# Transformer layer with self-attention, gated cross-attention and entmax-routed feed-forward block

A Trainium2 kernel in raw Bass, and a series of changes to it. Each change is traced through the code, then its result is given.

The kernel takes eight batches of 512 rows by 256 features through one layer, and each batch iteration is cut into 64 ticks. While the self-attention of one batch fills the ticks, the first layer norm and the projections of a later batch and the dense stages of an earlier one are placed at fixed ticks, the dense units in the order of `PLAN`. Five engine programs run side by side: the sync engine issues transfers, TensorE multiplies, ScalarE and VectorE read PSUM, and GpSimd computes powers and elementwise products. All order between them comes from hand-placed semaphores, many of whose wait values `At.times` computes from the batch number. The two banks of `y_ps` pass from unit to unit through `y_full` and `y_taken`, while `x_ps` has its own counters such as `t1_taken`, `z2_taken` and `qk_taken`.

## The inputs

The reference program's inputs, by name, type and shape:

~~~text
x: float32 [8, 512, 256]
ctx_1024: float32 [8, 64, 256]
L0_attn_Wq: float32 [256, 256]
L0_attn_bq: float32 [256]
L0_attn_Wk: float32 [256, 256]
L0_attn_bk: float32 [256]
L0_attn_Wv: float32 [256, 256]
L0_attn_bv: float32 [256]
L0_attn_Wo: float32 [256, 256]
L0_xattn_ln_gamma: float32 [256]
L0_xattn_ln_beta: float32 [256]
L0_xattn_w_q: float32 [256, 1024]
L0_xattn_w_kv: float32 [256, 2048]
L0_xattn_w_out: float32 [1024, 256]
L0_xattn_b_out: float32 [256]
L0_xattn_gate: float32 [1]
L0_ffn_proj: float32 [256, 16]
L0_ffn_C1: float32 [16, 128]
L0_ffn_Win1: float32 [257, 128]
L0_ffn_Wout1: float32 [1024, 128]
L0_ffn_C2: float32 [16, 128]
L0_ffn_Win2: float32 [1025, 128]
L0_ffn_Wout2: float32 [256, 128]
~~~

## The kernel

This version passes the check below. Parts that the changes do not touch are left out, as marked.

~~~python
from contextlib import ExitStack
import numpy as np
import concourse.bass as bass
from concourse import mybir
from concourse.alu_op_type import AluOpType as ALU
ACT = mybir.ActivationFunctionType
AX = mybir.AxisListType.X
F32 = mybir.dt.float32
F32R = mybir.dt.float32r
P = 128
B, N, D = 8, 512, 256
H = 16
DH = D // H
SK = 64
XD = 64
INNER = H * XD
R = 128
O = 1024
E = 16
KT = D // P
TT = N // P
CH = 4
HC = H // CH
PAIRS = H // 2
TICKS = CH * TT * HC
VW = 32
EPS = 1e-5
NEG = -4e9
S_PROD = 3 * DH
S_MASK = S_PROD + 2
S_ALL = S_MASK + 2
S_TICK = [[20 + 7 * q + 3 * n for n in range(2)] for q in range(TT)]
T_TICK = [[t + 6 for t in S_TICK[q]] for q in range(TT)]
O_TICK = [T_TICK[q][1] + 2 for q in range(TT)]
X1_TICK = (10, 12)
QK_TICK = (15, 17, 19, 21)
FFN_TICK = 13
_UNITS = ([(t, "V", t) for t in range(2)] + [(1 + q, "OT", q) for q in range(TT)]
          + [(6 + k, "ON", k) for k in range(KT)] + [(9 + n, "WO", n) for n in range(2)]
          + [(8, "AT", 0), (9, "G", 0), (10, "G", 1)] + [(FFN_TICK, "H", m) for m in range(O // P)]
          + [(FFN_TICK + 2, "Y", n) for n in range(2)] + [(17 + k, "X2", k) for k in range(KT)]
          + [(S_TICK[q][n], "S", 2 * q + n) for q in range(TT) for n in range(2)]
          + [(T_TICK[q][n], "T", 2 * q + n) for q in range(TT) for n in range(2)]
          + [(O_TICK[q], "O", q) for q in range(TT)]
          + [(58 + k, "X3", k) for k in range(KT)] + [(61, "Z1", 0)])
PLAN = sorted(_UNITS, key=lambda u: u[0])
FFN_END = ("AT", "G", "H", "Y")
PLAN_FIRST = [u for u in PLAN if u[1] not in FFN_END]
PLAN_LAST = [u for u in PLAN if u[1] != "V"]
PLAN_END = [u for u in PLAN if u[1] in FFN_END]
TICK = {(kind, i): t for t, kind, i in PLAN}
SU_W, SU_O1, SU_O2, SU_BIAS, SU_V, SU_CTX, SU_PAIR = 0, 8, 10, 11, 12, 14, 16
PAIR_UNITS = 11
SETUP_UNITS = SU_PAIR + PAIRS * PAIR_UNITS
MAX_UNITS = HC * TT + 1
EN = 38
EN_VAR, EN_DELTA = 5, EN - 3
CONSTS = 45
class At:
    def __init__(self, reg, off):
        self.reg, self.off = reg, off
    def __add__(self, n):
        return At(self.reg, self.off + n)
    def times(self, k, c):
        return self.off * k + c if self.reg is None else self.reg * k + (self.off * k + c)
    def row(self):
        return bass.ds(self.times(1, 0), 1)
def wait(eng, sem, value):
    if not (isinstance(value, int) and value <= 0):
        eng.wait_ge(sem, value)
def wait_apart(eng, passed, sem, value):
    if not (isinstance(value, int) and value <= 0):
        eng.wait_ge(sem, value)
        eng.sem_inc(passed, 1)
def build_kernel(nc, x, ctx_in, wq, bq, wk, bk, wv, bv, wo, gamma, beta, xwq, xwkv, xwo, xbo, gate,
                 proj, c1, win1, wout1, c2, win2, wout2, out, a_scr, b_scr):
    with ExitStack() as ctx:
        def sb(name, shape, dt=F32):
            return ctx.enter_context(nc.sbuf_tensor(name, shape, dt))
        def sem(name):
            return ctx.enter_context(nc.semaphore(name))
# ... lines 82 to 159 left out
        st_ps = ctx.enter_context(nc.psum_tensor("st_ps", [P, 2, N], F32))
        sm_ps = ctx.enter_context(nc.psum_tensor("sm_ps", [P, 2, N], F32))
        pv_ps = ctx.enter_context(nc.psum_tensor("pv_ps", [P, N], F32))
        x_ps = ctx.enter_context(nc.psum_tensor("x_ps", [P, N], F32))
        y_ps = ctx.enter_context(nc.psum_tensor("y_ps", [P, 2, N], F32))
# ... lines 165 to 188 left out
        sm_taken = sem("sm_taken")
        nm_hi = sem("nm_hi")
        ln_stat = [sem(f"ln_stat{n}") for n in range(3)]
        ln_var = [sem(f"ln_var{n}") for n in range(3)]
        ln_rstd = [sem(f"ln_rstd{n}") for n in range(3)]
        ln_out = [sem(f"ln_out{n}") for n in range(3)]
        t1_full = sem("t1_full")
        t1_hi = sem("t1_hi")
        t1_taken = sem("t1_taken")
        qk_full = sem("qk_full")
        qk_hi_done = sem("qk_hi_done")
        qk_taken = sem("qk_taken")
        pj_full = sem("pj_full")
        pj_taken = sem("pj_taken")
        z2_full = sem("z2_full")
        z2_taken = sem("z2_taken")
        y_full = sem("y_full")
        y_taken = [sem("y_taken0"), sem("y_taken1")]
# ... lines 207 to 230 left out
        def bank(g, kind, i):
            return order(g, kind, i) % 2
        def y_of(g, kind, i):
            return y_ps[:, bank(g, kind, i)]
        def done(g, kind, i):
            return y_taken[bank(g, kind, i)]
        def nth(g, value, per_plan):
            return value if g.reg is None else g.reg * per_plan + value
        def fill(pe, g, kind, i, after=()):
            n = order(g, kind, i)
            for u in after:
                if bank(g, *u) != n % 2:
                    taken(pe, g, *u)
            wait(pe, y_taken[n % 2], nth(g, n // 2, len(PLAN) // 2))
            return y_ps[:, n % 2]
        def filled(eng, g, kind, i):
            n = order(g, kind, i)
            eng.wait_ge(y_full, nth(g, n + 1, len(PLAN)))
            return y_ps[:, n % 2]
        def taken(eng, g, kind, i):
            n = order(g, kind, i)
            eng.wait_ge(y_taken[n % 2], nth(g, n // 2 + 1, len(PLAN) // 2))
        def has_body(g):
            return ("Z1", 0) in [u[1:] for u in plan(g)]
        def has_end(g):
            return ("AT", 0) in [u[1:] for u in plan(g)]
        def s_fill(pe, u):
            wait(pe, y_taken[u % 2], u // 2)
            return y_ps[:, u % 2]
        def s_filled(eng, u):
            eng.wait_ge(y_full, u + 1)
            return y_ps[:, u % 2]
        def s_taken(eng, u):
            eng.wait_ge(y_taken[u % 2], u // 2 + 1)
        def in_chunk_order(ap):
            return ap.rearrange("p (mc d j) -> p mc j d", j=2, d=DH)
        def in_order(ap):
            return ap.rearrange("p (mc j d) -> p mc j d", j=2, d=DH)
        def head(c, r):
            return 8 * (r % 2) + 2 * c + r // 2
        def ln_bc(ap, n):
            return ap.unsqueeze(2).broadcast_to([P, ap.shape[1], n])
        block = ctx.enter_context(nc.Block())
        @block.sync
        def _(sp):
            def load_xa(a):
                wait_apart(sp, sp_passed, ln_out[0], a.times(4, 0))
                sp.dma_start(xa[:], x[a.row()].rearrange("a (t p) d -> p (a t) d", p=P)).then_inc(xa_in, 16)
            def load_res(g):
                if g.reg is None and g.off == 0:
                    sp.wait_ge(y_full, SU_CTX + KT)
                else:
                    taken(sp, g + -1, "O", 2)
                    sp.sem_inc(sp_passed, 1)
                    taken(sp, g + -1, "O", 3)
                    sp.sem_inc(sp_passed, 1)
                sp.dma_start(res[:], x[g.row()].rearrange("a (t p) d -> p (a t) d", p=P)).then_inc(res_in, 16)
            def load_a(g, first=False):
                if first:
                    sp.wait_ge(as_out, 16 * 4 * PAIRS)
                else:
                    filled(sp, g + -1, "S", 7)
                    sp.sem_inc(sp_passed, 1)
                sp.dma_start(a_cat[:].bitcast(F32), a_scr[g.row()].rearrange("a p h k c -> (a p) h k c")).then_inc(a_in, 16)
            def load_b(g, first=False):
                if first:
                    sp.wait_ge(bs_out, 16 * PAIRS)
                else:
                    filled(sp, g + -1, "O", 3)
                    sp.sem_inc(sp_passed, 1)
                sp.dma_start(b_cat[:], b_scr[g.row()].rearrange("a p h c -> (a p) h c")).then_inc(b_in, 16)
            def fill_stack(a, c):
                wait_apart(sp, sp_passed, qk_taken, a.times(4, 4))
                wait(sp, st_full, (a + -1).times(TICKS, 16 * c + 16))
                for j, st, parts in ((0, q_st, (qk_hi, qk_hi, qk_lo)), (2, k_st, (qk_hi, qk_lo, qk_hi))):
                    for m in range(2):
                        for n, part in enumerate(parts):
                            p0 = 64 * m + DH * n
                            sp.dma_start(st[p0:p0 + DH, 2 * c:2 * c + 2, :].bitcast(F32),
                                         part[32 * c:32 * c + 32, j + m, :].bitcast(F32)).then_inc(refill[c], 16)
# ... lines 311 to 317 left out
            def load_pair(p):
                if p >= 2:
                    sp.wait_ge(y_full, SU_PAIR + PAIR_UNITS * (p - 1))
                else:
                    sp.wait_ge(y_full, SU_O1)
                cols = slice(P * p, P * p + P)
                t = w_st[:, p % 2]
                sp.dma_start(t[:, 0].rearrange("p (k c) -> p k c", k=KT),
                             xwq[:, cols].rearrange("(k p) c -> p k c", p=P)).then_inc(ws_in[p % 2], 16)
                sp.dma_start(t[:, 1].rearrange("p (k c) -> p k c", k=KT),
                             xwkv[:, cols].rearrange("(k p) c -> p k c", p=P)).then_inc(ws_in[p % 2], 16)
                sp.dma_start(t[:, 2].rearrange("p (k c) -> p k c", k=KT),
                             xwkv[:, INNER + P * p:INNER + P * p + P].rearrange("(k p) c -> p k c", p=P)
                             ).then_inc(ws_in[p % 2], 16)
                sp.dma_start(t[:, 3], xwo[cols, :]).then_inc(ws_in[p % 2], 16)
# ... lines 333 to 366 left out
            for m in range(2):
                for st, row, kind in ((q_st, S_PROD, 0), (q_st, S_PROD + 1, 1), (k_st, S_PROD, 2),
                                      (k_st, S_PROD + 1, 3), (k_st, S_MASK, 4), (k_st, S_MASK + 1, 4)):
                    p0 = 64 * m + row
                    sp.dma_start(st[p0:p0 + 1, :, :].bitcast(F32),
                                 (ones_row.unsqueeze(1) if kind == 4 else mask_rows[:, kind:kind + 1, :])
                                 .broadcast_to([1, 2 * CH, N])).then_inc(rows_in, 16)
            for c in range(CH):
                fill_stack(At(None, 0), c)
            load_pair(0)
            load_pair(1)
            for c in range(2):
                fill_maxrow(At(None, 0), c)
            def store(g):
                for n in range(2):
                    taken(sp, g + 1, "Y", n)
                    sp.sem_inc(sp_passed, 1)
                sp.dma_start(out[g.row()].rearrange("a (t p) d -> p (a t) d", p=P), res3[:]).then_inc(out_done, 16)
            def iteration(b, setup=False, store_=True, load=True, project=True):
                if load:
                    load_xa(b + 2)
                if store_:
                    store(b + -2)
                for c in range(CH):
                    if setup:
                        for p in (2 * c, 2 * c + 1):
                            store_a(p, 0)
# ... lines 394 to 399 left out
                    if c < 2:
                        fill_maxrow(b, c + 2)
                    elif project:
                        fill_maxrow(b + 1, c - 2)
                    if c == 3:
                        load_a(b, first=setup)
                        load_b(b, first=setup)
                        load_res(b)
            load_xa(At(None, 1))
            iteration(At(None, 0), setup=True, store_=False)
            iteration(At(None, 1), store_=False)
            with sp.Fori(2, B - 2) as it:
                iteration(At(it, 0))
            iteration(At(None, B - 2), load=False)
            iteration(At(None, B - 1), load=False, project=False)
            store(At(None, B - 2))
            store(At(None, B - 1))
            sp.wait_ge(out_done, 16 * B)
        @block.tensor
        def _(pe):
            def mm(dst, lhs, rhs, start, stop, **kw):
                return nc.tensor.matmul(dst, lhs, rhs, start=start, stop=stop, **kw)
            def mm3(dst, pairs):
                last = None
                for n, (lh, ll, rh, rl) in enumerate(pairs):
                    end = n == len(pairs) - 1
                    mm(dst, lh, rh, n == 0, False)
                    mm(dst, lh, rl, False, False)
                    last = mm(dst, ll, rh, False, end)
                return last
            def scores(b, c, i, r):
                e = 16 * c + 4 * i + r
                if i == 0 and r == 0:
                    pe.wait_ge(maxrow[c], b.times(64, 64))
                wait(pe, exp_done, b.times(TICKS, e - 1))
                m, h = r % 2, 2 * c + r // 2
                rows_ = slice(64 * m, 64 * m + S_ALL)
                mm(st_ps[:, e % 2], k_st[rows_, h, P * i:P * i + P], q_st[rows_, h, :], True, True).then_inc(st_full, 1)
            def values(b, c, i):
                s = 4 * c + i
                pe.wait_ge(exp_done, b.times(TICKS, 4 * s + 4))
                if i == 0:
                    wait(pe, ot_done, b.times(CH, c))
                    if c == 0 and b.reg is None and b.off == 0:
                        s_taken(pe, SU_V)
# ... lines 445 to 452 left out
            def for_max(b, c, i, r):
                u = MAX_UNITS * c + 4 * i + r
                if i == 0 and r == 0:
                    pe.wait_ge(refill[c], b.times(192, 192))
                wait(pe, sm_taken, b.times(CH * MAX_UNITS, u - 1))
                m, h = r % 2, 2 * c + r // 2
                rows_ = slice(64 * m, 64 * m + S_MASK)
                mm(sm_ps[:, u % 2], q_st[rows_, h, P * i:P * i + P], k_st[rows_, h, :], True, True).then_inc(sm_full, 1)
            def turn_max(b, c):
                u = MAX_UNITS * c + 16
                pe.wait_ge(sm_taken, b.times(CH * MAX_UNITS, u))
                mm(sm_ps[0:16, u % 2, 0:P], mx[:, c % 2, :], ident[:], True, True).then_inc(sm_full, 1)
            def turn_x1(a, k):
                pe.wait_ge(ln_out[0], a.times(4, 4))
                if a.reg is not None or a.off > 2:
                    wait(pe, pj_taken, a.times(1, -2))
                wait(pe, t1_taken, a.times(2, k))
                for t in range(TT):
                    last = nc.tensor.transpose(x_ps[:, P * t:P * t + P], xn1[:, t, P * k:P * k + P], ident[:])
                last.then_inc(t1_full, 1)
            def qk(a, j):
                if j == 0:
                    wait(pe, t1_taken, a.times(2, 2))
                    if a.reg is not None or a.off > 2:
                        wait(pe, z2_taken, a.times(1, -2))
                wait(pe, qk_taken, a.times(4, j))
                cols = slice(P * (j % 2), P * (j % 2) + P)
                mm3(x_ps[:], [(w_hi[:, j // 2, k, cols], w_lo[:, j // 2, k, cols], x1t_hi[:, k, :], x1t_lo[:, k, :])
                              for k in range(KT)]).then_inc(qk_full, 1)
            def v_tiles(y, n):
                for t in (2 * n, 2 * n + 1):
# ... lines 484 to 529 left out
            def router(g):
                for k in range(KT):
                    taken(pe, g, "X3", k)
                if g.reg is not None or g.off + 2 < B:
                    pe.wait_ge(qk_taken, (g + 2).times(4, 4))
                wait(pe, z2_taken, g.times(1, 0))
                for t in range(TT):
                    tok = slice(P * t, P * t + P)
# ... lines 538 to 551 left out
            def gate_of(g, n):
                y = fill(pe, g, "G", n, after=[("AT", 0)])
                mm(y, c12[:, n, :], a_t, True, True).then_inc(y_full, 1)
            def up(g, m):
                if m == 0:
                    pe.wait_ge(zl, g.times(1, 0))
                    pe.wait_ge(pj_taken, g.times(1, 0))
                    if g.reg is not None or g.off + 2 < B:
                        pe.wait_ge(t1_taken, (g + 2).times(2, 2))
                y = fill(pe, g, "H", m)
                cols = slice(P * m, P * m + P)
                mm3(y, [(wout1_hi[:, cols], wout1_lo[:, cols], z_hi[:], z_lo[:])]).then_inc(y_full, 1)
                for k in ([m - 1] if m > 0 else []) + ([m] if m == O // P - 1 else []):
                    taken(pe, g, "H", k)
                    mm(x_ps[:], win2_f[:, k, :], h_t[:, k % 2, :], k == 0, k == O // P - 1).then_inc(z2_full, 1)
            def result(g, n):
                pe.wait_ge(z2_taken, g.times(1, 0))
                y = fill(pe, g, "Y", n)
                for t in (2 * n, 2 * n + 1):
                    last = mm(y[:, D * (t % 2):D * (t % 2) + D], z2g[:, P * t:P * t + P], wout2_t[:], True, True)
                last.then_inc(y_full, 1)
            def dense(g, t):
                for tick, kind, i in plan(g):
                    if tick != t:
                        continue
                    if kind == "V":
                        v_tiles(fill(pe, g, "V", i), i)
                    if kind == "OT":
                        turn_o(g, i)
                    if kind == "ON":
                        turn_xn(fill(pe, g, "ON", i, after=[("OT", 2), ("OT", 3)] if i == 0 else ()), i)
                    if kind == "WO":
                        out_proj(g, i)
                    if kind == "X2":
                        pe.wait_ge(ln_out[1], g.times(4, 4))
                        turn_xn(fill(pe, g, "X2", i), i)
                    if kind == "S":
                        x_scores(g, i // 2, i % 2)
                    if kind == "T":
                        x_turn(g, i // 2, i % 2)
                    if kind == "O":
                        x_out(g, i)
                    if kind == "X3":
                        pe.wait_ge(ln_out[2], g.times(4, 4))
                        turn_xn(fill(pe, g, "X3", i), i)
                    if kind == "Z1":
                        router(g)
                        z1(g)
                    if kind == "AT":
                        turn_a(g)
                    if kind == "G":
                        gate_of(g, i)
                    if kind == "H":
                        up(g, i)
                    if kind == "Y":
                        result(g, i)
            def projections(b, t):
                if t in X1_TICK:
                    turn_x1(b + 1, X1_TICK.index(t))
                if t in QK_TICK:
                    qk(b + 1, QK_TICK.index(t))
# ... lines 613 to 642 left out
            def setup_unit(p, n):
                u0 = SU_PAIR + PAIR_UNITS * p
                t = w_st[:, p % 2]
                y = s_fill(pe, u0 + n)
                if n == 0:
                    pe.wait_ge(ws_in[p % 2], 64 * (p // 2 + 1))
                    turn_pair(y, [t[:, 0, P * f:P * f + P] for f in range(2)]).then_inc(y_full, 1)
                if n in (1, 2):
                    for k in range(KT):
                        last = mm(y, t[:, n, P * k:P * k + P], ctx_t[:, k, :], k == 0, k == KT - 1)
                    last.then_inc(y_full, 1)
                if 3 <= n < 7:
                    m, j = (n - 3) // 2, (n - 3) % 2
                    hd = slice(XD * j, XD * j + XD)
                    mm(y, xwq_t[hd, p % 2, P * m:P * m + P], kv_t[hd, p % 2, 0, :], True, True).then_inc(y_full, 1)
                if n >= 7:
                    for b2 in range(2):
                        bb = 2 * (n - 7) + b2
                        for j in range(2):
                            hd = slice(XD * j, XD * j + XD)
                            last = mm(y[hd, D * b2:D * b2 + D], kv_t[hd, p % 2, 1, SK * bb:SK * bb + SK], t[hd, 3, :],
                                      True, True, tile_position=(XD * j, XD * j))
                    last.then_inc(y_full, 1)
            def setup(t):
                if t == 0:
                    setup_ctx(0)
                    setup_ctx(1)
                for n in range(PAIR_UNITS):
                    if t % 8 == (0, 1, 1, 2, 2, 3, 3, 4, 5, 6, 7)[n]:
                        setup_unit(t // 8, n)
            def iteration(b, project=True, has_setup=False):
                for c in range(CH):
                    for i in range(TT):
# ... lines 676 to 718 left out
        def _(act):
            def run(dst, src, f=ACT.Copy, **kw):
                return nc.scalar.activation(dst, src, f, **kw)
            def softmax_exp(b, t):
                act.wait_ge(st_full, b.times(TICKS, t + 1))
                if t % HC == 0:
                    wait(act, pv_done, b.times(16, t // HC - 1))
                run(probs[:, t // HC % 2, t % HC, :], st_ps[:, t % 2], ACT.Exp, scale=DH ** -0.5).then_inc(exp_done, 1)
            def save_chunk(b, c):
# ... lines 728 to 734 left out
            def qk_hi_part(a, j):
                act.wait_ge(qk_full, a.times(4, j + 1))
                if j == 0:
                    for c in range(CH):
                        wait(act, refill[c], a.times(192, 0))
                run(qk_hi[:, j, :], x_ps[:], ACT.Identity, bias=bqk[:, j:j + 1]).then_inc(qk_hi_done, 1)
            def projections(b, t):
                if t in X1_TICK:
                    x1_hi(b + 1, X1_TICK.index(t))
                if t in QK_TICK:
                    qk_hi_part(b + 1, QK_TICK.index(t))
            def dense(g, t):
                for tick, kind, i in plan(g):
                    if tick != t or kind in ("V", "OT", "WO", "S", "O", "Y"):
                        continue
                    if kind == "G" and i == 0:
                        continue
                    y, read = filled(act, g, kind, i), done(g, kind, i)
                    if kind == "ON":
                        run(xt_hi[:, i, :], y).then_inc(on_hi, 1)
                    if kind == "X2":
                        gb = dict(scale=ln_gb[:, 0, i:i + 1], bias=ln_gb[:, 1, i:i + 1])
                        run(xt_hi[:, i, :], y, ACT.Identity, **gb)
                        run(xt_f[:, i, :], y, ACT.Identity, **gb).then_inc(read, 1)
                    if kind == "T":
                        q, n = i // 2, i % 2
                        run(pt[:, q % 2, 4 * n:4 * n + 4, :], y.rearrange("p (a b) -> p a b", b=P)).then_inc(read, 1)
                    if kind == "X3":
                        run(xt_hi[:, i, :], y).then_inc(x3_hi, 1)
                    if kind == "Z1":
                        run(z1s, y, ACT.Identity, bias=zbias[:, 0:1]).then_inc(read, 1)
                    if kind == "AT":
                        run(a_t, y[0:E, :]).then_inc(read, 1)
                    if kind == "G":
                        run(g2s, y).then_inc(read, 1)
                    if kind == "H":
                        wait(act, z2_full, (g + -1).times(O // P, max(i - 1, 0)))
                        run(h_t[:, i % 2, :], y, ACT.Gelu).then_inc(read, 1)
                for q in range(TT):
                    for n in range(2):
                        if t == S_TICK[q][n] + 2 and ("S", 2 * q + n) in [u[1:] for u in plan(g)]:
                            taken(act, g, "S", 2 * q + n)
                            half_px = px[:, q % 2, 8 * n:8 * n + 8, :]
                            run(half_px, half_px, ACT.Exp, scale=XD ** -0.5).then_inc(c_exp, 1)
                if t == TICK["G", 1] + 1 and has_end(g):
                    taken(act, g, "G", 0)
                    run(z_hi[:], z1g).then_inc(zh, 1)
            def setup_unit(p, n):
                u = SU_PAIR + PAIR_UNITS * p + n
                y = s_filled(act, u)
                done = y_taken[u % 2]
                if n == 0:
                    run(xwq_t[:, p % 2, 0:D], y[:, 0:D]).then_inc(done, 1)
                if n in (1, 2):
                    run(kv_t[:, p % 2, n - 1, :], y).then_inc(done, 1)
                if 3 <= n < 7:
                    m, j = (n - 3) // 2, (n - 3) % 2
                    if n == 3:
                        wait(act, as_out, 64 * p)
                    run(a_cat[:, 0, m, :].rearrange("p (b j s) -> p b j s", b=B, j=2)[:, :, j, :],
                        y.rearrange("p (b s) -> p b s", b=B)).then_inc(w_hi_done, 1)
                if n >= 7:
                    if n == 7:
                        wait(act, bs_out, 16 * p)
                    run(b_cat[:, 2 * (n - 7):2 * (n - 7) + 2, :], y.rearrange("p (b f) -> p b f", b=2), ACT.Identity,
                        scale=gate_t[:, 1:2]).then_inc(done, 1)
            def setup(t):
                if t == 0:
                    for k in range(KT):
                        run(ctx_t[:, k, :], s_filled(act, SU_CTX + k)).then_inc(y_taken[k % 2], 1)
                for n in range(PAIR_UNITS):
                    if t % 8 == (0, 1, 1, 2, 2, 3, 3, 4, 5, 6, 7)[n]:
                        setup_unit(t // 8, n)
            def iteration(b, project=True, has_setup=False):
                for t in range(TICKS):
                    softmax_exp(b, t)
# ... lines 811 to 847 left out
        def _(dve):
            def minus(dst, a, b):
                return nc.vector.tensor_tensor(dst, a, b, ALU.subtract)
            def lo_part(dst, full, hi):
                return minus(dst, full, hi.bitcast(F32))
# ... lines 853 to 858 left out
            def negate_max(b, c):
# ... lines 860 to 863 left out
                else:
                    wait(dve, maxrow[c + 2], b.times(64, 0))
                src = sm_ps[0:16, u % 2, 0:P]
                nc.vector.tensor_scalar(nm[:, c % 2, 0, :], src, -1.0, None, ALU.mult).then_inc(nm_hi, 1)
# ... lines 868 to 871 left out
            def ln_stats(n, src, b, tiles):
                for t in tiles:
                    nc.vector.bn_stats(stat[:, n, t, :], src[:, t, :]).then_inc(ln_stat[n], 1)
            def ln_moments(n, b):
                wait_apart(dve, dve_passed, ln_stat[n], b.times(8, 4))
                for t in range(TT):
                    nc.vector.bn_aggr(mv[:, n, t, :], stat[:, n, t, :]).then_inc(ln_stat[n], 1)
                dve.wait_ge(ln_stat[n], b.times(8, 8))
                mul, add = (1.0 + EPS, EPS * EPS) if n == 1 else (1.0, EPS)
                nc.vector.tensor_scalar(var[:, n, :], mv[:, n, :, 1], mul, add, ALU.mult, ALU.add).then_inc(ln_var[n], 1)
            def ln_apply(n, dst, src, b, tiles):
                if 0 in tiles:
                    dve.wait_ge(ln_rstd[n], b.times(1, 1))
                for t in tiles:
                    nc.vector.tensor_scalar(dst[:, t, :], src[:, t, :], mv[:, n, t, 0:1], rstd[:, n, t:t + 1],
                                            ALU.subtract, ALU.mult).then_inc(ln_out[n], 1)
            def ln1_a(a):
                dve.wait_ge(xa_in, a.times(16, 16))
                ln_stats(0, xa, a, range(TT))
            def ln1_b(a):
                wait(dve, t1_full, a.times(2, 0))
                ln_apply(0, xn1, xa, a, range(TT))
            def x1_lo(a, k):
                dve.wait_ge(t1_hi, a.times(2, k + 1))
                lo_part(x1t_lo[:, k, :], x_ps[:], x1t_hi[:, k, :]).then_inc(t1_taken, 1)
            def qk_lo_part(a, j):
                dve.wait_ge(qk_hi_done, a.times(4, j + 1))
                nc.vector.scalar_tensor_tensor(out=qk_lo[:, j, :], in0=x_ps[:], scalar=bqk[:, j:j + 1],
                                               in1=qk_hi[:, j, :].bitcast(F32), op0=ALU.add, op1=ALU.subtract
                                               ).then_inc(qk_taken, 1)
            def save_v(y, read, b, n):
                if n == 0:
                    wait(dve, pv_done, b.times(16, 0))
                nc.vector.tensor_tensor(v_all[:, 2 * n:2 * n + 2, :, 0:DH],
                                        y.rearrange("p (t h d) -> p t h d", t=2, d=DH),
                                        bv_all[:].rearrange("p (h d) -> p h d", d=DH).unsqueeze(1)
                                        .broadcast_to([P, 2, H, DH]), ALU.add).then_inc(read, 1)
            def projections(b, t):
                if t == 6:
                    ln1_a(b + 1)
                if t == 7:
                    ln_moments(0, b + 1)
                if t == 9:
                    ln1_b(b + 1)
                if t - 1 in X1_TICK:
                    x1_lo(b + 1, X1_TICK.index(t - 1))
                if t - 1 in QK_TICK:
                    qk_lo_part(b + 1, QK_TICK.index(t - 1))
            def heads_out(g, q):
                y = filled(dve, g, "OT", q).rearrange("p (h w) -> p h w", w=VW)
                nc.vector.reciprocal(rc[:, q, :], y[:, :, DH]).then_inc(rcp, 1)
                dve.wait_ge(rcp, g.times(4, q + 1))
                nc.vector.tensor_tensor(xn[:, q, :].rearrange("p (m cj d) -> p cj m d", m=2, d=DH),
                                        y[:, :, 0:DH].rearrange("p (cj m) d -> p cj m d", m=2),
                                        rc[:, q, :].rearrange("p (cj m) -> p cj m", m=2).unsqueeze(3)
                                        .broadcast_to([P, 2 * CH, 2, DH]), ALU.mult
                                        ).then_inc(done(g, "OT", q), 1)
            def add(dst, src, y, t0, n, read):
                nc.vector.tensor_tensor(dst[:, t0:t0 + n, :], y[:, 0:n * D].rearrange("p (t f) -> p t f", f=D),
                                        src[:, t0:t0 + n, :], ALU.add).then_inc(read, 1)
# ... lines 932 to 937 left out
            def x_sums(g, q, n):
                k = 2 * q + n
                dve.wait_ge(c_exp, g.times(8, k + 1))
                nc.vector.tensor_reduce(cst[:, n, 1, :], px[:, q % 2, 8 * n:8 * n + 8, :], axis=AX, op=ALU.add
                                        ).then_inc(c_sum, 1)
                dve.wait_ge(c_sum, g.times(8, k + 1))
                wait(dve, c_norm, g.times(8, max(k - 1, 0)))
                nc.vector.reciprocal(cst[:, n, 2, :], cst[:, n, 1, :]).then_inc(c_rcp, 1)
            en_n = [0]
# ... lines 947 to 949 left out
            def entmax(g, part):
                V = nc.vector
                def after():
                    dve.wait_ge(en_step, g.times(EN, en_n[0]))
                def after_apart():
                    wait_apart(dve, dve_passed, en_step, g.times(EN, en_n[0]))
                def flat(ap):
                    return ap.rearrange("p a b -> p (a b)")
# ... lines 958 to 1033 left out
            def dense(g, t):
                kinds = {u[1:] for u in plan(g)}
                for tick, kind, i in plan(g):
# ... lines 1037 to 1055 left out
                    if kind == "O":
                        if i == 0:
                            dve.wait_ge(bo_added, g.times(1, 1))
                            wait(dve, out_done, g.times(16, 0))
                        add(res3, res, filled(dve, g, kind, i), i, 1, read)
                    if kind == "X3":
                        dve.wait_ge(x3_hi, g.times(2, i + 1))
                        lo_part(xt_lo[:, i, :], y, xt_hi[:, i, :]).then_inc(read, 1)
                    if kind == "Y":
                        add(res3, res3, filled(dve, g, kind, i), 2 * i, 2, read)
                if has_body(g):
                    for n in range(2):
                        if t == TICK["WO", n] + 2:
                            taken(dve, g, "WO", n)
                            ln_stats(1, res, g, (2 * n, 2 * n + 1))
                    if t == TICK["WO", 1] + 2:
                        ln_moments(1, g)
                    if t == TICK["WO", 1] + 4:
                        ln_apply(1, xn, res, g, (0, 1))
                    if t == TICK["WO", 1] + 5:
                        ln_apply(1, xn, res, g, (2, 3))
                    for q in range(TT):
                        for n in range(2):
                            if t == S_TICK[q][n] + 3:
                                x_sums(g, q, n)
                        if t == O_TICK[q] + 2:
                            taken(dve, g, "O", q)
                            ln_stats(2, res3, g, (q,))
                    if t == O_TICK[3] + 2:
                        ln_moments(2, g)
                    if t == O_TICK[3] + 4:
                        ln_apply(2, xn, res3, g, range(TT))
                    if t == TICK["Z1", 0] + 1:
                        entmax(g, 0)
                if has_end(g):
                    if t in (1, 3, 5, 7):
                        entmax(g + -1, (t + 1) // 2)
                    if t == TICK["G", 0] + 1:
                        y = filled(dve, g, "G", 0)
                        taken(dve, g + -1, "Z1", 0)
                        nc.vector.tensor_tensor(z1g, y, z1s, ALU.mult).then_inc(done(g, "G", 0), 1)
                    if t == TICK["G", 1] + 2:
                        dve.wait_ge(zh, g.times(1, 0))
                        lo_part(z_lo[:], z1g, z_hi[:]).then_inc(zl, 1)
                    if t == FFN_TICK + 1:
                        dve.wait_ge(z2_full, g.times(O // P, 0))
                        taken(dve, g, "G", 1)
                        nc.vector.scalar_tensor_tensor(out=z2g, in0=x_ps[:], scalar=zbias[:, 1:2], in1=g2s,
                                                       op0=ALU.add, op1=ALU.mult).then_inc(z2_taken, 1)
            def setup(t):
                p = t // 8
                for n in range(3, 7):
                    if t % 8 == (2, 2, 3, 3)[n - 3]:
# ... lines 1109 to 1111 left out
                        if n == 3:
                            wait(dve, as_out, 64 * p)
                        dst, hi = (a_cat[:, part, m, :].rearrange("p (b j s) -> p b j s", b=B, j=2)[:, :, j, :]
                                   for part in (1, 0))
                        lo_part(dst, y_ps[:, u % 2].rearrange("p (b s) -> p b s", b=B), hi).then_inc(y_taken[u % 2], 1)
            def iteration(b, project=True, has_setup=False):
                for t in range(TICKS):
                    c, i, r = t // 16, t // 4 % 4, t % 4
# ... lines 1120 to 1152 left out
            for n in range(2):
                dve.wait_ge(w_hi_done, SU_O1 + n + 1)
                lo_part(wout1_lo[:, N * n:N * n + N], y_ps[:, n % 2], wout1_hi[:, N * n:N * n + N]
                        ).then_inc(y_taken[n % 2], 1)
            ln_moments(0, first)
            ln1_b(first)
            for k in range(KT):
                x1_lo(first, k)
            s_taken(dve, SU_BIAS)
            for j in range(4):
                qk_lo_part(first, j)
            dve.wait_ge(const_ready, CONSTS)
            for n in range(2):
                save_v(s_filled(dve, SU_V + n), y_taken[n], first, n)
            for c in range(2):
                for i in range(TT):
                    for r in range(HC):
                        reduce_max(first, c, i, r)
                negate_max(first, c)
            iteration(first, has_setup=True)
            iteration(At(None, 1))
            with dve.Fori(2, B - 1) as it:
                iteration(At(it, 0))
            iteration(At(None, B - 1), project=False)
            for g in (B - 1, B):
                for t in range(TICKS):
                    dense(At(None, g), t)
        @block.gpsimd
        def _(gp):
            G = nc.gpsimd
            def const(ins):
                ins.then_inc(const_ready, 1)
            def deviation(n, b):
                gp.wait_ge(ln_var[n], b.times(1, 1))
                G.tensor_tensor(rstd[:, n, :], var[:, n, :], half[:, 0, :], ALU.pow).then_inc(ln_rstd[n], 1)
            def entmax_powers(g):
                gp.wait_ge(en_step, g.times(EN, EN_VAR))
                G.tensor_tensor(en_v[:, 4, :], en_v[:, 3, :], half[:, 0, :], ALU.pow).then_inc(en_rstd, 1)
                gp.wait_ge(en_step, g.times(EN, EN_DELTA))
                G.tensor_tensor(en_v[:, 9, :], en_v[:, 3, :], half[:, 1, :], ALU.pow).then_inc(en_sqrt, 1)
            def dense(g):
                deviation(1, g)
                gp.wait_ge(ln_out[1], g.times(4, 4))
                G.tensor_tensor(res[:], res[:], bo_all[:].unsqueeze(1).broadcast_to([P, TT, D]), ALU.add
                                ).then_inc(bo_added, 1)
                for q in range(TT):
                    for n in range(2):
                        gp.wait_ge(c_rcp, g.times(8, 2 * q + n + 1))
                        part = px[:, q % 2, 8 * n:8 * n + 8, :]
                        G.tensor_tensor(part, part, ln_bc(cst[:, n, 2, :], SK), ALU.mult).then_inc(c_norm, 1)
                deviation(2, g)
            const(G.memset(ident[:], 0.0))
            const(G.memset(half[:, 0, :], -0.5))
            const(G.memset(half[:, 1, :], 0.5))
            const(G.memset(mask_rows, 0.0))
            const(G.memset(seg[:], 1.0))
            const(G.memset(v_all[:, :, :, DH:VW], 1.0))
            for k in range(E):
                const(G.memset(ramp[:, :, k:k + 1], float(k + 1)))
                const(G.memset(inv_ramp[:, :, k:k + 1], 1.0 / (k + 1)))
            gp.wait_ge(const_ready, 6 + 2 * E)
            const(G.affine_select(out=ident[:], in_=ident[:], compare_op=ALU.not_equal, fill=1.0, base=0,
                                  pattern=[[-1, P]], channel_multiplier=1))
            const(G.memset(mask_rows[:, 0, 0:1], 1.0))
            const(G.memset(mask_rows[:, 1, N - 1:N], 1.0))
            const(G.memset(mask_rows[:, 2, N - 1:N], NEG))
            const(G.memset(mask_rows[:, 3, 0:1], NEG))
            const(G.memset(ones_row, 1.0))
            const(G.memset(seg[:, :, :, 0:1], 0.0))
            deviation(0, At(None, 0))
            gp.wait_ge(tanh_done, 1)
            G.tensor_scalar(bo_all[:], bo_all[:], gate_t[:, 1:2], None, ALU.mult).then_inc(bo_done, 1)
            gp.wait_ge(bo_done, 1)
            deviation(0, At(None, 1))
            deviation(0, At(None, 2))
            dense(At(None, 0))
            with gp.Fori(2, B - 1) as it:
                entmax_powers(At(it, -2))
                deviation(0, At(it, 1))
                dense(At(it, -1))
            for g in (B - 2, B - 1):
                entmax_powers(At(None, g - 1))
                dense(At(None, g))
            entmax_powers(At(None, B - 1))
_INS = ["x", "ctx_1024", "L0_attn_Wq", "L0_attn_bq", "L0_attn_Wk", "L0_attn_bk", "L0_attn_Wv", "L0_attn_bv",
        "L0_attn_Wo", "L0_xattn_ln_gamma", "L0_xattn_ln_beta", "L0_xattn_w_q", "L0_xattn_w_kv", "L0_xattn_w_out",
        "L0_xattn_b_out", "L0_xattn_gate", "L0_ffn_proj", "L0_ffn_C1", "L0_ffn_Win1", "L0_ffn_Wout1", "L0_ffn_C2",
        "L0_ffn_Win2", "L0_ffn_Wout2"]
def kernel(**inputs):
# ... lines 1242 to 1245 left out
    for name in _INS:
        a = np.ascontiguousarray(inputs[name])
        arrays[f"in_{name}"] = a
        args.append(nc.dram_tensor(f"in_{name}", a.shape, F32, kind="ExternalInput").ap())
    out = nc.dram_tensor("out_x", (B, N, D), F32, kind="ExternalOutput").ap()
    a_scr = nc.dram_tensor("a_scr", (B, P, 2, KT, INNER), F32, kind="Internal").ap()
    b_scr = nc.dram_tensor("b_scr", (B, P, PAIRS, D), F32, kind="Internal").ap()
# ... lines 1253 to 1256 left out
~~~

## The check

Each version is built for the chip and then run in the instruction-level simulator with its race detector on. The run must end, and the outputs must be finite and agree with the reference within bounds. A version can fail by a data race (a PSUM bank conflict among them), a semaphore race, a deadlock, NaN or inf, wrong values, a read of memory that it has not written, or a refusal by the build. The simulator fills memory that was never written with NaN and refuses most reads of bytes that still belong to an earlier tile.

## Change 1, to the kernel above

This one passes the check and is taken as given; a later change starts from it.

~~~diff
--- before.py
+++ after.py
@@ -29,20 +29,37 @@
 S_PROD = 3 * DH
 S_MASK = S_PROD + 2
 S_ALL = S_MASK + 2
-S_TICK = [[20 + 7 * q + 3 * n for n in range(2)] for q in range(TT)]
-T_TICK = [[t + 6 for t in S_TICK[q]] for q in range(TT)]
-O_TICK = [T_TICK[q][1] + 2 for q in range(TT)]
-X1_TICK = (10, 12)
-QK_TICK = (15, 17, 19, 21)
-FFN_TICK = 13
-_UNITS = ([(t, "V", t) for t in range(2)] + [(1 + q, "OT", q) for q in range(TT)]
-          + [(6 + k, "ON", k) for k in range(KT)] + [(9 + n, "WO", n) for n in range(2)]
-          + [(8, "AT", 0), (9, "G", 0), (10, "G", 1)] + [(FFN_TICK, "H", m) for m in range(O // P)]
-          + [(FFN_TICK + 2, "Y", n) for n in range(2)] + [(17 + k, "X2", k) for k in range(KT)]
+V_TICK = (0, 1)
+OT_TICK = (2, 3, 4, 5)
+ON_TICK = (7, 8)
+WO_TICK = (10, 11)
+X2_TICK = (16, 17)
+S_TICK = ((20, 23), (27, 30), (34, 37), (41, 44))
+T_TICK = ((26, 29), (33, 36), (40, 43), (47, 50))
+O_TICK = (31, 38, 45, 52)
+X3_TICK = (58, 59)
+Z1_TICK = 61
+AT_TICK = 10
+G_TICK = (11, 12)
+FFN_TICK = 15
+Y_TICK = (18, 18)
+X1_TICK = (11, 13)
+QK_TICK = (18, 20, 22, 24)
+LN1_TICK = (6, 7, 9)
+LN2_TICK = (14, 15, 16)
+LN3_TICK = (54, 56)
+EN_TICK = (1, 3, 5, 7)
+SUM_TICK = ((23, 26), (30, 33), (37, 40), (44, 47))
+Z2_TICK = 17
+_UNITS = ([(t, "V", i) for i, t in enumerate(V_TICK)] + [(t, "OT", i) for i, t in enumerate(OT_TICK)]
+          + [(t, "ON", i) for i, t in enumerate(ON_TICK)] + [(AT_TICK, "AT", 0)]
+          + [(t, "WO", i) for i, t in enumerate(WO_TICK)] + [(t, "G", i) for i, t in enumerate(G_TICK)]
+          + [(FFN_TICK, "H", m) for m in range(O // P)] + [(t, "Y", i) for i, t in enumerate(Y_TICK)]
+          + [(t, "X2", i) for i, t in enumerate(X2_TICK)]
           + [(S_TICK[q][n], "S", 2 * q + n) for q in range(TT) for n in range(2)]
           + [(T_TICK[q][n], "T", 2 * q + n) for q in range(TT) for n in range(2)]
-          + [(O_TICK[q], "O", q) for q in range(TT)]
-          + [(58 + k, "X3", k) for k in range(KT)] + [(61, "Z1", 0)])
+          + [(t, "O", i) for i, t in enumerate(O_TICK)]
+          + [(t, "X3", i) for i, t in enumerate(X3_TICK)] + [(Z1_TICK, "Z1", 0)])
 PLAN = sorted(_UNITS, key=lambda u: u[0])
 FFN_END = ("AT", "G", "H", "Y")
 PLAN_FIRST = [u for u in PLAN if u[1] not in FFN_END]
@@ -776,7 +793,7 @@
                             taken(act, g, "S", 2 * q + n)
                             half_px = px[:, q % 2, 8 * n:8 * n + 8, :]
                             run(half_px, half_px, ACT.Exp, scale=XD ** -0.5).then_inc(c_exp, 1)
-                if t == TICK["G", 1] + 1 and has_end(g):
+                if t == G_TICK[1] + 1 and has_end(g):
                     taken(act, g, "G", 0)
                     run(z_hi[:], z1g).then_inc(zh, 1)
             def setup_unit(p, n):
@@ -1081,16 +1098,16 @@
                         if t == O_TICK[q] + 2:
                             taken(dve, g, "O", q)
                             ln_stats(2, res3, g, (q,))
-                    if t == O_TICK[3] + 2:
+                    if t == LN3_TICK[0]:
                         ln_moments(2, g)
-                    if t == O_TICK[3] + 4:
+                    if t == LN3_TICK[1]:
                         ln_apply(2, xn, res3, g, range(TT))
-                    if t == TICK["Z1", 0] + 1:
+                    if t == Z1_TICK + 1:
                         entmax(g, 0)
                 if has_end(g):
-                    if t in (1, 3, 5, 7):
-                        entmax(g + -1, (t + 1) // 2)
-                    if t == TICK["G", 0] + 1:
+                    if t in EN_TICK:
+                        entmax(g + -1, 1 + EN_TICK.index(t))
+                    if t == G_TICK[0] + 1:
                         y = filled(dve, g, "G", 0)
                         taken(dve, g + -1, "Z1", 0)
                         nc.vector.tensor_tensor(z1g, y, z1s, ALU.mult).then_inc(done(g, "G", 0), 1)
~~~

## Change 2, on top of change 1

~~~diff
--- before.py
+++ after.py
@@ -65,7 +65,6 @@
 PLAN_FIRST = [u for u in PLAN if u[1] not in FFN_END]
 PLAN_LAST = [u for u in PLAN if u[1] != "V"]
 PLAN_END = [u for u in PLAN if u[1] in FFN_END]
-TICK = {(kind, i): t for t, kind, i in PLAN}
 SU_W, SU_O1, SU_O2, SU_BIAS, SU_V, SU_CTX, SU_PAIR = 0, 8, 10, 11, 12, 14, 16
 PAIR_UNITS = 11
 SETUP_UNITS = SU_PAIR + PAIRS * PAIR_UNITS
@@ -1082,18 +1081,18 @@
                         add(res3, res3, filled(dve, g, kind, i), 2 * i, 2, read)
                 if has_body(g):
                     for n in range(2):
-                        if t == TICK["WO", n] + 2:
+                        if t == WO_TICK[n] + 2:
                             taken(dve, g, "WO", n)
                             ln_stats(1, res, g, (2 * n, 2 * n + 1))
-                    if t == TICK["WO", 1] + 2:
+                    if t == LN2_TICK[0]:
                         ln_moments(1, g)
-                    if t == TICK["WO", 1] + 4:
+                    if t == LN2_TICK[1]:
                         ln_apply(1, xn, res, g, (0, 1))
-                    if t == TICK["WO", 1] + 5:
+                    if t == LN2_TICK[2]:
                         ln_apply(1, xn, res, g, (2, 3))
                     for q in range(TT):
                         for n in range(2):
-                            if t == S_TICK[q][n] + 3:
+                            if t == SUM_TICK[q][n]:
                                 x_sums(g, q, n)
                         if t == O_TICK[q] + 2:
                             taken(dve, g, "O", q)
@@ -1111,10 +1110,10 @@
                         y = filled(dve, g, "G", 0)
                         taken(dve, g + -1, "Z1", 0)
                         nc.vector.tensor_tensor(z1g, y, z1s, ALU.mult).then_inc(done(g, "G", 0), 1)
-                    if t == TICK["G", 1] + 2:
+                    if t == G_TICK[1] + 2:
                         dve.wait_ge(zh, g.times(1, 0))
                         lo_part(z_lo[:], z1g, z_hi[:]).then_inc(zl, 1)
-                    if t == FFN_TICK + 1:
+                    if t == Z2_TICK:
                         dve.wait_ge(z2_full, g.times(O // P, 0))
                         taken(dve, g, "G", 1)
                         nc.vector.scalar_tensor_tensor(out=z2g, in0=x_ps[:], scalar=zbias[:, 1:2], in1=g2s,
~~~

The change deletes the `TICK` dictionary and makes the remaining conditions in the vector engine's `dense` read the tick tables, which puts `ln_moments(1, g)` and the `z2g` step one tick later. Two things are to be checked: whether no expression left in the kernel still looks up `TICK`, and whether `LN2_TICK` and `Z2_TICK` let the `X2` and `result` waits on `ln_out[1]` and `z2_taken` be met without a cycle.

After the earlier edits the printed lookups of `TICK` are five, all on VectorE: `TICK["WO", n] + 2`, `TICK["WO", 1]` plus 2, 4 and 5, and `TICK["G", 1] + 2`. The diff rewrites every one. `WO_TICK[n] + 2` still gives 12 and 13, `LN2_TICK[1]` and `LN2_TICK[2]` still give 15 and 16, `G_TICK[1] + 2` is 14, and `SUM_TICK` equals `S_TICK[q][n] + 3` in all eight entries. No printed expression needs the dictionary, and only two steps move.

`ln_moments(1, g)` goes from 13 to 14, behind the statistics of ticks 12 and 13. GpSimd's `deviation(1, g)` turns it into `ln_rstd[1]`, first awaited by `ln_apply` at 15. On TensorE, `turn_x1` at 13 and `up` at 15 wait for neither.

The `z2g` step goes from 16 to 17. It needs `z2_full` at 8g, which `up` issues at 15, and the read of `G` 1 at 12. The `X2` units at 16 and 17 wait for `ln_out[1]` and their bank. The `z2_taken` waits in `result` and `qk` stand at 18, so neither step sits behind its own waiter.

Verdict: it passes the check.

Result: the version passed the check.

## Change 3, on top of change 2

~~~diff
--- before.py
+++ after.py
@@ -30,25 +30,25 @@
 S_MASK = S_PROD + 2
 S_ALL = S_MASK + 2
 V_TICK = (0, 1)
-OT_TICK = (2, 3, 4, 5)
-ON_TICK = (7, 8)
-WO_TICK = (10, 11)
-X2_TICK = (16, 17)
+OT_TICK = (2, 2, 3, 4)
+ON_TICK = (6, 7)
+WO_TICK = (9, 10)
+X2_TICK = (17, 18)
 S_TICK = ((20, 23), (27, 30), (34, 37), (41, 44))
 T_TICK = ((26, 29), (33, 36), (40, 43), (47, 50))
 O_TICK = (31, 38, 45, 52)
 X3_TICK = (58, 59)
 Z1_TICK = 61
-AT_TICK = 10
-G_TICK = (11, 12)
-FFN_TICK = 15
-Y_TICK = (18, 18)
-X1_TICK = (11, 13)
-QK_TICK = (18, 20, 22, 24)
-LN1_TICK = (6, 7, 9)
-LN2_TICK = (14, 15, 16)
+AT_TICK = 11
+G_TICK = (12, 13)
+FFN_TICK = 16
+Y_TICK = (19, 19)
+X1_TICK = (3, 5)
+QK_TICK = (6, 8, 10, 12)
+LN1_TICK = (46, 48, 50)
+LN2_TICK = (12, 14, 15)
 LN3_TICK = (54, 56)
-EN_TICK = (1, 3, 5, 7)
+EN_TICK = (0, 5, 8, 10)
 SUM_TICK = ((23, 26), (30, 33), (37, 40), (44, 47))
 Z2_TICK = 17
 _UNITS = ([(t, "V", i) for i, t in enumerate(V_TICK)] + [(t, "OT", i) for i, t in enumerate(OT_TICK)]
@@ -289,9 +289,9 @@
         block = ctx.enter_context(nc.Block())
         @block.sync
         def _(sp):
-            def load_xa(a):
+            def load_xa(a, row=None):
                 wait_apart(sp, sp_passed, ln_out[0], a.times(4, 0))
-                sp.dma_start(xa[:], x[a.row()].rearrange("a (t p) d -> p (a t) d", p=P)).then_inc(xa_in, 16)
+                sp.dma_start(xa[:], x[(row or a).row()].rearrange("a (t p) d -> p (a t) d", p=P)).then_inc(xa_in, 16)
             def load_res(g):
                 if g.reg is None and g.off == 0:
                     sp.wait_ge(y_full, SU_CTX + KT)
@@ -387,6 +387,7 @@
                     sp.dma_start(st[p0:p0 + 1, :, :].bitcast(F32),
                                  (ones_row.unsqueeze(1) if kind == 4 else mask_rows[:, kind:kind + 1, :])
                                  .broadcast_to([1, 2 * CH, N])).then_inc(rows_in, 16)
+            load_xa(At(None, 1))
             for c in range(CH):
                 fill_stack(At(None, 0), c)
             load_pair(0)
@@ -489,8 +490,6 @@
             def qk(a, j):
                 if j == 0:
                     wait(pe, t1_taken, a.times(2, 2))
-                    if a.reg is not None or a.off > 2:
-                        wait(pe, z2_taken, a.times(1, -2))
                 wait(pe, qk_taken, a.times(4, j))
                 cols = slice(P * (j % 2), P * (j % 2) + P)
                 mm3(x_ps[:], [(w_hi[:, j // 2, k, cols], w_lo[:, j // 2, k, cols], x1t_hi[:, k, :], x1t_lo[:, k, :])
@@ -573,7 +572,7 @@
                     pe.wait_ge(zl, g.times(1, 0))
                     pe.wait_ge(pj_taken, g.times(1, 0))
                     if g.reg is not None or g.off + 2 < B:
-                        pe.wait_ge(t1_taken, (g + 2).times(2, 2))
+                        pe.wait_ge(qk_taken, (g + 2).times(4, 4))
                 y = fill(pe, g, "H", m)
                 cols = slice(P * m, P * m + P)
                 mm3(y, [(wout1_hi[:, cols], wout1_lo[:, cols], z_hi[:], z_lo[:])]).then_inc(y_full, 1)
@@ -923,12 +922,12 @@
                                         bv_all[:].rearrange("p (h d) -> p h d", d=DH).unsqueeze(1)
                                         .broadcast_to([P, 2, H, DH]), ALU.add).then_inc(read, 1)
             def projections(b, t):
-                if t == 6:
-                    ln1_a(b + 1)
-                if t == 7:
-                    ln_moments(0, b + 1)
-                if t == 9:
-                    ln1_b(b + 1)
+                if t == LN1_TICK[0]:
+                    ln1_a(b + 2)
+                if t == LN1_TICK[1]:
+                    ln_moments(0, b + 2)
+                if t == LN1_TICK[2]:
+                    ln1_b(b + 2)
                 if t - 1 in X1_TICK:
                     x1_lo(b + 1, X1_TICK.index(t - 1))
                 if t - 1 in QK_TICK:
@@ -1177,9 +1176,13 @@
             s_taken(dve, SU_BIAS)
             for j in range(4):
                 qk_lo_part(first, j)
+            second = At(None, 1)
+            ln1_a(second)
+            ln_moments(0, second)
             dve.wait_ge(const_ready, CONSTS)
             for n in range(2):
                 save_v(s_filled(dve, SU_V + n), y_taken[n], first, n)
+            ln1_b(second)
             for c in range(2):
                 for i in range(TT):
                     for r in range(HC):
@@ -1206,7 +1209,7 @@
                 G.tensor_tensor(en_v[:, 4, :], en_v[:, 3, :], half[:, 0, :], ALU.pow).then_inc(en_rstd, 1)
                 gp.wait_ge(en_step, g.times(EN, EN_DELTA))
                 G.tensor_tensor(en_v[:, 9, :], en_v[:, 3, :], half[:, 1, :], ALU.pow).then_inc(en_sqrt, 1)
-            def dense(g):
+            def dense(g, project=True):
                 deviation(1, g)
                 gp.wait_ge(ln_out[1], g.times(4, 4))
                 G.tensor_tensor(res[:], res[:], bo_all[:].unsqueeze(1).broadcast_to([P, TT, D]), ALU.add
@@ -1216,6 +1219,8 @@
                         gp.wait_ge(c_rcp, g.times(8, 2 * q + n + 1))
                         part = px[:, q % 2, 8 * n:8 * n + 8, :]
                         G.tensor_tensor(part, part, ln_bc(cst[:, n, 2, :], SK), ALU.mult).then_inc(c_norm, 1)
+                if project:
+                    deviation(0, g + 3)
                 deviation(2, g)
             const(G.memset(ident[:], 0.0))
             const(G.memset(half[:, 0, :], -0.5))
@@ -1244,11 +1249,10 @@
             dense(At(None, 0))
             with gp.Fori(2, B - 1) as it:
                 entmax_powers(At(it, -2))
-                deviation(0, At(it, 1))
                 dense(At(it, -1))
             for g in (B - 2, B - 1):
                 entmax_powers(At(None, g - 1))
-                dense(At(None, g))
+                dense(At(None, g), project=False)
             entmax_powers(At(None, B - 1))
 _INS = ["x", "ctx_1024", "L0_attn_Wq", "L0_attn_bq", "L0_attn_Wk", "L0_attn_bk", "L0_attn_Wv", "L0_attn_bv",
         "L0_attn_Wo", "L0_xattn_ln_gamma", "L0_xattn_ln_beta", "L0_xattn_w_q", "L0_xattn_w_kv", "L0_xattn_w_out",
~~~

The change retimes the dense and projection units, runs the first layer norm one batch further ahead, adds an early `load_xa(At(None, 1))`, and alters the `x_ps` waits in `qk` and `up`. Two things are to be checked: whether each `ln1_a` passing its `xa_in` wait finds its own row in `xa` with no other load in flight, and whether `x_ps` stays ordered between `qk` and `up`.

`ln1_a(a)` waits for `xa_in` at 16a + 16, which allows one load for each row up to a. The diff adds `load_xa(At(None, 1))` ahead of `fill_stack` but leaves the call in front of `iteration(At(None, 0), setup=True, store_=False)`. Row 0 brings `xa_in` to 16, the early load of row 1 to 32, and the second load of row 1 to 48. The next load on that queue is `load_xa(b + 2)` for row 2, which waits for `ln_out[0]` at 8. `ln1_b(second)` supplies that count behind an `ln1_a(second)` that waited only for 32.

So no wait on 48 lies between the second load of row 1 and the load of row 2, and both write `xa`. The Trainium skill's DMA page says that a later transfer on one queue may finish its write before an earlier one, so row 1 can land over row 2. A second fault comes later, at tick 46: `ln1_a(2)` passes at 48 although row 2 is the load that brings 64.

`x_ps` itself is ordered: `router` still waits for `z2_taken` before the next iteration's `qk`, `qk` follows `t1_taken`, and `up` waits for all four reads through `qk_taken` at 4(g + 2) + 4. The two writes of `xa` race.

Verdict: it fails with a data race.

Result: the version failed with a data race.

~~~text
RaceCondition: Single-core race (core 0)
WRITE(xa) without proper synchronization with prior op WRITE(xa) that updates xa_in to 48, but this WRITE only waited on xa_in >= 32. Both are SDMA packets (numbered per (queue, engine) ring, over the whole run, in the order their producers registered them): prior is packets on HWDGE queue of SP (qSPDynamicHW) engines 0,1,2,3,4,5,6,7,8,9,10,11,12,13,14,15 (#99 on engine 0); current is packets on HWDGE queue of SP (qSPDynamicHW) engines 0,1,2,3,4,5,6,7,8,9,10,11,12,13,14,15 (#100 on engine 0): same ring (engine 0), but no packet from #99 up to (not including) #100 carries DMB or WB, and a bit o [cut]
[cut]
~~~

## Change 4, to the kernel above

~~~diff
--- before.py
+++ after.py
@@ -273,9 +273,9 @@
         block = ctx.enter_context(nc.Block())
         @block.sync
         def _(sp):
-            def load_xa(a):
+            def load_xa(a, row=None):
                 wait_apart(sp, sp_passed, ln_out[0], a.times(4, 0))
-                sp.dma_start(xa[:], x[a.row()].rearrange("a (t p) d -> p (a t) d", p=P)).then_inc(xa_in, 16)
+                sp.dma_start(xa[:], x[(row or a).row()].rearrange("a (t p) d -> p (a t) d", p=P)).then_inc(xa_in, 16)
             def load_res(g):
                 if g.reg is None and g.off == 0:
                     sp.wait_ge(y_full, SU_CTX + KT)
@@ -371,6 +371,7 @@
                     sp.dma_start(st[p0:p0 + 1, :, :].bitcast(F32),
                                  (ones_row.unsqueeze(1) if kind == 4 else mask_rows[:, kind:kind + 1, :])
                                  .broadcast_to([1, 2 * CH, N])).then_inc(rows_in, 16)
+            load_xa(At(None, 1))
             for c in range(CH):
                 fill_stack(At(None, 0), c)
             load_pair(0)
~~~

The change gives `load_xa` an optional `row` argument and adds a call `load_xa(At(None, 1))` ahead of the first `fill_stack` calls. Two things are to be checked: whether `ln_out[0]` can reach 4 without the `fill_stack` and `load_pair` transfers now queued behind that wait, and whether every `xa_in` count that `ln1_a` waits for means its own row has landed in `xa` with no other load writing it.

The added call waits for `ln_out[0]` at 4, which `ln1_b(first)` supplies on VectorE. `fill_stack(At(None, 0), c)`, now queued behind it, waits for `qk_taken` at 4. That count comes from `qk_lo_part(first, j)`, which follows `ln1_b(first)` in VectorE's program and reads projections that begin with `turn_x1`, itself waiting for `ln_out[0]`. The new wait is met before the one behind it, so nothing blocks here.

The old `load_xa(At(None, 1))` before the first `iteration` remains, so row 1 is loaded twice. `xa_in` goes to 16 with row 0, 32 with the early load and 48 with the repeat, which waits only for `ln_out[0]` at 4. At tick 6 of the first iteration `ln1_a(b + 1)` waits for 32, already met by the early load. Its `bn_stats` reads `xa` with nothing ordering it against the repeat's write.

That overlap carries equal bytes, but the count stays 16 ahead: `ln1_a(2)` passes at 48, while row 2 brings 64. Row 2's load is itself unordered with the repeat, but needs `ln_out[0]` at 8, after tick 9. The read at tick 6 races first.

Verdict: it fails with a data race.

Result: the version failed with a data race.

~~~text
RaceCondition: Single-core race (core 0)
READ(xa) without proper synchronization with prior op WRITE(xa) that updates xa_in to 48, but this READ only waited on xa_in >= 32. The prior op is SDMA packets on HWDGE queue of SP (qSPDynamicHW) engines 0,1,2,3,4,5,6,7,8,9,10,11,12,13,14,15 (#99 on engine 0).
Prior Instruction I-168 :  SP DMACopy out=[dt.float32@xa_set:[[1024, 128], [256, 4], [1, 256]]] in=[dt.float32@in_x_set+131072:[[256, 128], [32768, 4], [1, 256]]] queue=qSPDynamicHW mode=Copy oob_is_err=True cce_op=AluOpType.bypass single_packet=False ant_dge_precooked=True  update:S[xa_in]+=16
Current Instruction I-6180 : DVE BNStats wait:S[xa_in]>=32 out=[dt.float32@stat_set:[[72, 128], [1, 6]]] in=[dt.float32@xa_set:[[1024, 128], [1, 256]]]  update:S[ln_stat0]++1
~~~
